# Start-up of the mixer phase: order of the first loads, zeroing of the product buffer, and the first Pool steps

A Trainium2 kernel in raw Bass, reviewed for correctness before it was run.

## The reference

~~~python
import numpy as np
import jax
import jax.numpy as jnp
def _softmax(x, axis=-1):
    return jax.nn.softmax(x, axis=axis)
def _gelu(x):
    return jax.nn.gelu(x, approximate=True)
def _silu(x):
    return jax.nn.silu(x)
def _sigmoid(x):
    return jax.nn.sigmoid(x)
def _layernorm(x, axis=-1, eps=1e-05):
    m = jnp.mean(x, axis=axis, keepdims=True)
    v = jnp.var(x, axis=axis, keepdims=True)
    return (x - m) / jnp.sqrt(v + eps)
def _scatter_add(tgt, idx, src, axis=0):
    return tgt.at[idx].add(src)
def _segment_sum(src, seg, n):
    return jax.ops.segment_sum(src, seg, n)
kernel_name = 'mk_flamingo_gated_d1_seqx_r4_9703c6'
def setup_inputs(seed: int=0):
    np.random.seed(seed)
    _w = jnp.asarray
    def _rec_inputs():
        import jax
        import jax.numpy as jnp
        _rk = jax.random.key(seed)
        x = 0.0003765 + 1 * jax.random.normal(jax.random.fold_in(_rk, 1), (8, 256, 512), jnp.float32)
        _lenS = 256 - jax.random.randint(jax.random.fold_in(_rk, 7), (8,), 0, max(1, 256 // 4) + 1, jnp.int32)
        _lenS2 = 256 - jax.random.randint(jax.random.fold_in(_rk, 8), (8,), 0, max(1, 256 // 4) + 1, jnp.int32)
        _ctx_2048P = jax.random.normal(jax.random.fold_in(_rk, 11), (8, 16, 512), jnp.float32)
        _ctx_2048c = jax.random.dirichlet(jax.random.fold_in(_rk, 511), 0.3 * jnp.ones((16,), jnp.float32), (8, 256))
        _ctx_2048t = jnp.einsum('bsk,bkd->bsd', _ctx_2048c, _ctx_2048P)
        _ctx_2048t = _ctx_2048t * jax.lax.rsqrt(jnp.mean(jnp.square(_ctx_2048t)) + 1e-12) * 0.953939
        ctx_2048 = -0.000292821 + 1.00034 * (_ctx_2048t + 0.3 * jax.random.normal(jax.random.fold_in(_rk, 611), (8, 256, 512), jnp.float32))
        _g = jax.random.normal(jax.random.fold_in(_rk, 9001), (2, 1), jnp.float32)
        _g = jnp.sign(_g) * jnp.maximum(jnp.abs(_g), 1.0) + (_g == 0) * 1.0
        g_xattn = _g[0]
        g_ffn = _g[1]
        return (x, ctx_2048, g_xattn, g_ffn)
    x, ctx_2048, g_xattn, g_ffn = _rec_inputs()
    def _L0_xattn_setup():
        import jax, jax.numpy as jnp
        import numpy as np
        key = jax.random.key(seed)
        k1, k2, k3, k4, k5 = jax.random.split(key, 5)
        B, D_MODEL, L = (2, 256, 512)
        HEAD_DIM = 8
        H = D_MODEL // HEAD_DIM
        return {'k': jax.random.normal(k1, (B, D_MODEL, L), dtype=jnp.float32), 'v': jax.random.normal(k2, (B, D_MODEL, L), dtype=jnp.float32), 'q': jax.random.normal(k3, (B, D_MODEL, L), dtype=jnp.float32), 'ssm_kernel': jax.random.normal(k4, (H, L), dtype=jnp.float32), 'D': jax.random.normal(k5, (H,), dtype=jnp.float32), 'head_dim': HEAD_DIM}
    _L0_xattn_all = _L0_xattn_setup()
    _L0_xattn_in = {k: v for k, v in _L0_xattn_all.items() if k in ('ssm_kernel', 'D')}
    del _L0_xattn_all
    def _L0_ffn_setup():
        import jax, jax.numpy as jnp
        import numpy as np
        N_BLOCKS = 6
        DIM = 512
        HIDDEN = 4 * DIM
        LN_EPS = 1e-05
        W_SCALE = 0.02
        def _block(x, w1, b1, w2, b2):
            h = jax.nn.gelu(jnp.einsum('bsd,hd->bsh', x, w1) + b1, approximate=False)
            return jnp.einsum('bsh,dh->bsd', h, w2) + b2 + x
        def _layernorm(x, g, b):
            mu = jnp.mean(x, axis=-1, keepdims=True)
            var = jnp.mean(jnp.square(x - mu), axis=-1, keepdims=True)
            return (x - mu) * jax.lax.rsqrt(var + LN_EPS) * g + b
        key = jax.random.key(seed)
        ks = jax.random.split(key, 4)
        x = jax.random.normal(ks[0], (4, 512, DIM), dtype=jnp.float32)
        W1 = jax.random.normal(ks[1], (N_BLOCKS, HIDDEN, DIM), dtype=jnp.float32) * W_SCALE
        B1 = jnp.zeros((N_BLOCKS, HIDDEN), dtype=jnp.float32)
        W2 = jax.random.normal(ks[2], (N_BLOCKS, DIM, HIDDEN), dtype=jnp.float32) * W_SCALE
        B2 = jnp.zeros((N_BLOCKS, DIM), dtype=jnp.float32)
        LN_G = jnp.ones((N_BLOCKS - 1, DIM), dtype=jnp.float32)
        LN_B = jnp.zeros((N_BLOCKS - 1, DIM), dtype=jnp.float32)
        return {'x': x, 'W1': W1, 'B1': B1, 'W2': W2, 'B2': B2, 'LN_G': LN_G, 'LN_B': LN_B}
    _L0_ffn_all = _L0_ffn_setup()
    _L0_ffn_in = {k: v for k, v in _L0_ffn_all.items() if k in ('W1', 'B1', 'W2', 'B2', 'LN_G', 'LN_B')}
    del _L0_ffn_all
    return {'x': x, 'ctx_2048': ctx_2048, 'g_xattn': g_xattn, 'g_ffn': g_ffn, 'L0_xattn_ssm_kernel': _L0_xattn_in['ssm_kernel'], 'L0_xattn_D': _L0_xattn_in['D'], 'L0_ffn_W1': _L0_ffn_in['W1'], 'L0_ffn_B1': _L0_ffn_in['B1'], 'L0_ffn_W2': _L0_ffn_in['W2'], 'L0_ffn_B2': _L0_ffn_in['B2'], 'L0_ffn_LN_G': _L0_ffn_in['LN_G'], 'L0_ffn_LN_B': _L0_ffn_in['LN_B']}
def reference(x, ctx_2048, g_xattn, g_ffn, L0_xattn_ssm_kernel, L0_xattn_D, L0_ffn_W1, L0_ffn_B1, L0_ffn_W2, L0_ffn_B2, L0_ffn_LN_G, L0_ffn_LN_B):
    import jax
    import jax.numpy as jnp
    def _L0_xattn_ref(k, v, q, ssm_kernel, D, head_dim):
        import jax, jax.numpy as jnp
        import numpy as np
        B, HD, L = k.shape
        H = HD // head_dim
        fft_size = 2 * L
        k_ = k.reshape(B, H, head_dim, L)
        v_ = v.reshape(B, H, head_dim, L)
        q_ = q.reshape(B, H, head_dim, L)
        kv = jnp.einsum('bhil,bhjl->bijhl', k_, v_)
        kv_f = jnp.fft.rfft(kv, n=fft_size)
        kernel_f = jnp.fft.rfft(ssm_kernel, n=fft_size)
        y = jnp.fft.irfft(kv_f * kernel_f, n=fft_size)[..., :L]
        out = y + kv * D[None, None, None, :, None]
        out = jnp.einsum('bijhl,bhil->bjhl', out, q_)
        out = jnp.transpose(out, (0, 2, 1, 3)).reshape(B, H * head_dim, L)
        return out.astype(k.dtype)
    def _L0_ffn_ref(x, W1, B1, W2, B2, LN_G, LN_B):
        import jax, jax.numpy as jnp
        import numpy as np
        N_BLOCKS = 6
        DIM = 512
        HIDDEN = 4 * DIM
        LN_EPS = 1e-05
        W_SCALE = 0.02
        def _block(x, w1, b1, w2, b2):
            h = jax.nn.gelu(jnp.einsum('bsd,hd->bsh', x, w1) + b1, approximate=False)
            return jnp.einsum('bsh,dh->bsd', h, w2) + b2 + x
        def _layernorm(x, g, b):
            mu = jnp.mean(x, axis=-1, keepdims=True)
            var = jnp.mean(jnp.square(x - mu), axis=-1, keepdims=True)
            return (x - mu) * jax.lax.rsqrt(var + LN_EPS) * g + b
        for i in range(N_BLOCKS):
            x = _block(x, W1[i], B1[i], W2[i], B2[i])
            if i < N_BLOCKS - 1:
                x = _layernorm(x, LN_G[i], LN_B[i])
        return x
    x = x + jnp.tanh(g_xattn[0]) * _L0_xattn_ref(ctx_2048, ctx_2048, _layernorm(x, axis=-1), L0_xattn_ssm_kernel, L0_xattn_D, 8)
    x = x + jnp.tanh(g_ffn[0]) * _L0_ffn_ref(_layernorm(x, axis=-1), L0_ffn_W1, L0_ffn_B1, L0_ffn_W2, L0_ffn_B2, L0_ffn_LN_G, L0_ffn_LN_B)
    return x
_drawn_inputs = setup_inputs
def setup_inputs(seed=0):
    import zlib
    import numpy as np
    out = dict(_drawn_inputs(seed))
    spreads = {'L0_ffn_B1': (0.0, 0.8),
     'L0_ffn_B2': (0.0, 0.8),
     'L0_ffn_LN_G': (1.0, 0.6),
     'L0_ffn_LN_B': (0.0, 0.8)}
    factors = {'L0_ffn_W1': 4.605, 'L0_ffn_W2': 4.52}
    for name, (base, spread) in spreads.items():
        noise = np.random.default_rng([zlib.crc32(name.encode()), seed]).standard_normal(out[name].shape)
        drawn = base * np.exp(spread * noise) if base else spread * noise
        out[name] = jnp.asarray(drawn.astype(out[name].dtype))
    for name, factor in factors.items():
        out[name] = (out[name] * factor).astype(out[name].dtype)
    return out
~~~

## The kernel before

This version passed the check below.

Parts that the change does not touch are left out, as marked.

~~~python
from contextlib import ExitStack
import concourse.bass as bass
from concourse import mybir
P = 128
F32 = mybir.dt.float32
F32R = mybir.dt.float32r
ALU = mybir.AluOpType
ACT = mybir.ActivationFunctionType
AX_X = mybir.AxisListType.X
def free_view(tensor, offset, dims):
    whole = tensor[:]
    return bass.AP(tensor=whole.tensor, offset=whole.offset + offset, ap=[list(whole.ap[0])] + dims)
def flat(ap):
    return ap.rearrange("a p n -> p (a n)")
def flat_free(ap):
    return ap.rearrange("p a n -> p (a n)")
def mixer_mlp_kernel(nc, x, ctx_in, gates, taps, skip, weights, bias1, bias2, gamma, beta, out):
    NT, _, D = x.shape
    NL, NH = weights.shape[0], weights.shape[1]
    HEADS = taps.shape[0]
    LC = D // P
    NB, R = 8, 8
    ND = 4
    PAIRS = ND * NB * R + NB * R // 2
    WRAP = R + ND
    TERMS, SPAN = 2 * ND, R + ND - 1
    NG, GT = 4, NT // 4
    EPS = 1e-5
    PAD = P
    RESIDENT = 3 * NH // 4
    PIECES = ((0, 3), (1, 2))
    WSLOTS = 4
    CREDIT = 2
    y1_dram = nc.dram_tensor("mixed_scratch", (NT, P, D), F32, kind="Internal").ap()
    taps_dram = nc.dram_tensor("padded_taps_scratch", (HEADS, PAD + D), F32, kind="Internal").ap()
    with ExitStack() as ctx:
        def sb(name, shape, dt=F32, scope=ctx):
            return scope.enter_context(nc.sbuf_tensor(name, shape, dt))
        def sem(name):
            return ctx.enter_context(nc.semaphore(name))
        w1_hi, w1_lo, w2_hi, w2_lo = ([None] * NH for _ in range(4))
        early = {}
        def hold_weights(lo, hi, scope, tag):
            for name, table in (("w1_hi", w1_hi), ("w1_lo", w1_lo), ("w2_hi", w2_hi), ("w2_lo", w2_lo)):
                part = sb(f"{name}_{tag}", [P, hi - lo, D], F32R, scope)
                early.setdefault(id(table), part)
                for t in range(lo, hi):
                    table[t] = part[:, t - lo, :]
        def half_tile(table, t):
            return flat_free(early[id(table)][:, bass.ds(t, 1), :])
        hold_weights(0, RESIDENT, ctx, "a")
        xres = sb("xres", [P, NT, D])
        wstage = sb("wstage", [P, WSLOTS, D])
        ident = sb("ident", [P, P])
        b1 = sb("b1", [P, NL * NH])
        gate = sb("gate", [P, 2])
        gate_tanh = sb("gate_tanh", [P, 2])
        half_power = sb("half_power", [P, NT - GT])
        dma_const = sem("dma_const")
        dma_taps_in = sem("dma_taps_in")
        dma_taps_out = sem("dma_taps_out")
        dma_x = [sem(f"dma_x{i}") for i in range(4)]
        dma_c = [sem(f"dma_c{i}") for i in range(2)]
        dma_g = [sem(f"dma_g{i}") for i in range(2)]
        dma_wa = [sem(f"dma_wa{i}") for i in range(2)]
        dma_w = [sem(f"dma_w{i}") for i in range(WSLOTS)]
        dma_y1 = [sem(f"dma_y1_{i}") for i in range(4)]
        dma_vec = sem("dma_vec")
        dma_base = sem("dma_base")
        dma_out = sem("dma_out")
        ident_ready = sem("ident_ready")
        const_ready = sem("const_ready")
        wait_taken = sem("wait_taken")
        tanh_ready = sem("tanh_ready")
        taps_zero = sem("taps_zero")
        taps_ready = sem("taps_ready")
        dve_chain = sem("dve_chain")
        pool_chain = sem("pool_chain")
        stats1 = sem("stats1")
        st1_ready = sem("st1_ready")
        terms_added = sem("terms_added")
        terms_summed = sem("terms_summed")
        mix_copied = sem("mix_copied")
        rstd1 = sem("rstd1")
        qn_ready = sem("qn_ready")
        in_turned = sem("in_turned")
        qT_ready = sem("qT_ready")
        cT_ready = sem("cT_ready")
        pairs_ready = sem("pairs_ready")
        conv_done = sem("conv_done")
        y_used = sem("y_used")
        mix_ready = sem("mix_ready")
        out_turned = sem("out_turned")
        y1_ready = sem("y1_ready")
        stats2 = sem("stats2")
        rstd2 = sem("rstd2")
        x_ready = sem("x_ready")
        w_hi_ready = sem("w_hi_ready")
        w_ready = sem("w_ready")
        x_turned = sem("x_turned")
        xT_hi_ready = sem("xT_hi_ready")
        xT_ready = sem("xT_ready")
        mm1_done = sem("mm1_done")
        gelu_done = sem("gelu_done")
        h_ready = sem("h_ready")
        mm2_done = sem("mm2_done")
        biased = sem("biased")
        acc_free = sem("acc_free")
        sumsq = sem("sumsq")
        stats3 = sem("stats3")
        scaled = sem("scaled")
        fin_ready = sem("fin_ready")
        def standalone(eng):
            eng.sem_inc(wait_taken, 1)
        MM2 = NH - 1 + GT
        def rstd_chain(pool, link, mean, var, ve, tmp, rstd, nmr):
            standalone(pool)
            link(pool.tensor_scalar(ve, var, EPS, None, ALU.add))
            link(pool.tensor_tensor(rstd, ve, half_power[:, 0:ve.shape[-1]], ALU.pow))
            link(pool.tensor_tensor(tmp, rstd, rstd, ALU.mult))
            link(pool.tensor_tensor(tmp, tmp, ve, ALU.mult))
            standalone(pool)
            link(pool.tensor_scalar(tmp, tmp, -0.5, 1.5, ALU.mult, ALU.add))
            link(pool.tensor_tensor(rstd, rstd, tmp, ALU.mult))
            link(pool.tensor_tensor(tmp, mean, rstd, ALU.mult))
            standalone(pool)
            return pool.tensor_scalar(nmr, tmp, -1.0, None, ALU.mult)
        CH = 7
        def linker(eng, chain, base):
            n = [0]
            def link(ins):
                n[0] += 1
                ins.then_inc(chain, 1)
                eng.wait_ge(chain, base + n[0])
            return link, n
        with ExitStack() as scope:
            taps_sb = sb("taps_sb", [HEADS, PAD + D], F32, scope)
            skip_sb = sb("skip_sb", [HEADS, 1], F32, scope)
            ca = sb("ca", [P, 2, D], F32, scope)
            qn = sb("qn", [P, 2, D], F32, scope)
            qT = sb("qT", [P, 2, LC, 2, NB, WRAP], F32, scope)
            cT = sb("cT", [P, LC, 2, NB, WRAP], F32, scope)
            pairs = sb("pairs", [P, 2, LC, PAIRS], F32, scope)
            lags = sb("lags", [P, 2, D], F32, scope)
            prod = sb("prod", [P, 2, TERMS, 2, NB, SPAN], F32, scope)
            summed = sb("summed", [P, 2, 2, NB, SPAN], F32, scope)
            mixT = sb("mixT", [P, 2, LC, P], F32, scope)
            st1 = sb("st1", [P, NT, 6], F32, scope)
            mv1 = sb("mv1", [P, NT, 2], F32, scope)
            ln1 = sb("ln1", [P, 4, NT], F32, scope)
            st2 = sb("st2", [P, GT, 6], F32, scope)
            mv2 = sb("mv2", [P, GT, 2], F32, scope)
            ln2 = sb("ln2", [P, 4, GT], F32, scope)
            ps_y = scope.enter_context(nc.psum_tensor("ps_y", [P, 4, 512], F32))
            ps_q = scope.enter_context(nc.psum_tensor("ps_q", [P, LC, P], F32))
            ps_c = scope.enter_context(nc.psum_tensor("ps_c", [P, LC, P], F32))
            ps_o = scope.enter_context(nc.psum_tensor("ps_o", [P, LC * P], F32))
            ps_s = scope.enter_context(nc.psum_tensor("ps_s", [P, 512], F32))
            ROW = 2 * NB * SPAN
            BUF = TERMS * ROW
            def toeplitz(head):
                first = taps_dram[bass.ds(head, 1), 1:1 + P]
                return bass.AP(tensor=first.tensor, offset=first.offset, ap=[[1, P], [1, D]])
            def xtile(T):
                return flat_free(xres[:, bass.ds(T, 1), :])
            HPG = 2 * RESIDENT * GT // NT
            def halves(k):
                return [divmod(m, 2) for m in range(HPG * k // GT, HPG * (k + 1) // GT)]
            def last_two(T):
                return isinstance(T, int) and T >= NT - 2
            def over_tiles(eng, tile):
                tile(0, 0, True, False)
                with eng.Fori(0, NT // GT - 1) as i:
                    for k in range(1, GT):
                        tile(i, k, True, False)
                    tile(i + 1, 0, True, True)
                for k in range(1, GT):
                    tile(NT // GT - 1, k, k < GT - 1, False)
            block = scope.enter_context(nc.Block())
            @block.sync
            def _(sp):
                sp.dma_start(taps_sb[:, PAD:], taps).then_inc(dma_taps_in, 16)
                sp.dma_start(skip_sb[:], skip).then_inc(dma_taps_in, 16)
                for g in range(NG):
                    sp.dma_start(xres[:, GT * g:GT * g + GT, :], x[GT * g:GT * g + GT].rearrange("t p d -> p t d")
                                 ).then_inc(dma_x[g], 16)
                    if g == 0:
                        for k in range(2):
                            sp.dma_start(ca[:, k, :], ctx_in[k]).then_inc(dma_c[k], 16)
                        sp.wait_ge(taps_ready, 1)
                        sp.dma_start(taps_dram, taps_sb[:]).then_inc(dma_taps_out, 16)
                        sp.dma_start(gate[:], bass.AP(tensor=gates.tensor, offset=0, ap=[[0, P], [1, 2]])
                                     ).then_inc(dma_const, 16)
                        sp.dma_start(b1[:], bias1).then_inc(dma_const, 16)
                        sp.wait_ge(dma_taps_out, 16)
                        for h in range(2):
                            sp.dma_start(lags[:, h, :], toeplitz(h)).then_inc(dma_g[h], 16)
                def tile(i, k, ahead, _):
                    T = GT * i + k
                    if not last_two(T):
                        sp.wait_ge(in_turned, T + 1)
                        sp.dma_start(ca[:, k % 2, :], flat(ctx_in[bass.ds(T + 2, 1)])).then_inc(dma_c[k % 2], 16)
                    for t, half in halves(k):
                        m = HPG * i + 2 * t + half
                        sp.wait_ge(w_ready, m + 1)
                        sp.dma_start(wstage[:, half, :],
                                     flat(weights[0, bass.ds(HPG // 2 * i + t, 1), half])
                                     ).then_inc(dma_wa[half], 16)
                    if ahead:
                        for h in range(2):
                            sp.wait_ge(conv_done, 4 * T + 2 * h + 2)
                            sp.dma_start(lags[:, h, :], toeplitz(2 * T + 2 + h)).then_inc(dma_g[h], 16)
                    sp.wait_ge(y1_ready, T + 1)
                    sp.dma_start(flat(y1_dram[bass.ds(T, 1)]), xtile(T)).then_inc(dma_y1[k], 16)
                over_tiles(sp, tile)
            @block.tensor
            def _(pe):
                def turn_in(i, k, T, first=False):
                    if not first:
                        pe.wait_ge(qT_ready, T)
                    pe.wait_ge(dma_c[k % 2], 32 * i + 16 * (k // 2) + 16)
                    for c in range(LC):
                        pe.transpose(ps_c[:, c, :], ca[:, k % 2, c * P:(c + 1) * P], ident[:])
                    pe.wait_ge(qn_ready, T + 1)
                    for c in range(LC):
                        last = pe.transpose(ps_q[:, c, :], qn[:, k % 2, c * P:(c + 1) * P], ident[:])
                    last.then_inc(in_turned, 1)
                def conv(T, h, piece):
                    if piece == 0:
                        pe.wait_ge(pairs_ready, 2 * T + h + 1)
                        pe.wait_ge(dma_g[h], 16 * T + 16)
                    pe.wait_ge(y_used, 4 * T + 2 * h + piece + 1)
                    for s, lt in enumerate(PIECES[piece]):
                        for mt in range(lt + 1):
                            last = pe.matmul(ps_y[:, 2 * piece + s, 0:PAIRS],
                                             lags[:, h, (lt - mt) * P:(lt - mt + 1) * P], pairs[:, h, mt, :],
                                             start=(mt == 0), stop=(mt == lt))
                    last.then_inc(conv_done, 1)
                def add_terms(T, n_in_tile):
                    pe.wait_ge(y_used, 4 * T + n_in_tile + 3)
                    buf = (n_in_tile % 2) * BUF
                    for a in range(TERMS):
                        pe.matmul(ps_s[:, 0:2 * NB * R], ident[:], free_view(prod, buf + a * ROW, [[SPAN, 2 * NB], [1, R]]),
                                  start=(a == 0), stop=False, skip_group_check=True)
                    for d in range(1, ND):
                        last = pe.matmul(free_view(ps_s, 0, [[R, 2 * NB], [1, d]]), ident[:],
                                         free_view(prod, buf + (ND + d) * ROW + R, [[SPAN, 2 * NB], [1, d]]),
                                         start=False, stop=(d == ND - 1), skip_group_check=True)
                    last.then_inc(terms_added, 1)
                def turn_out(T, k):
                    pe.wait_ge(mix_ready, 3 * T + 3)
                    pe.wait_ge(mix_copied, T + 1)
                    for c in range(LC):
                        last = pe.transpose(ps_o[:, c * P:(c + 1) * P], mixT[:, k % 2, c, :], ident[:])
                    last.then_inc(out_turned, 1)
                def tile(i, k, ahead, _):
                    T = GT * i + k
                    conv(T, 0, 1)
                    conv(T, 1, 0)
                    conv(T, 1, 1)
                    if ahead:
                        conv(T + 1, 0, 0)
                    add_terms(T, 3)
                    if not last_two(T):
                        turn_in(i + (k + 2) // GT, (k + 2) % GT, T + 2)
                    turn_out(T, k)
                pe.wait_ge(ident_ready, 1)
                turn_in(0, 0, 0, first=True)
                turn_in(0, 1, 1)
                conv(0, 0, 0)
                over_tiles(pe, tile)
            @block.scalar
            def _(act):
# ... lines 274 to 293 left out
                def tile(i, k, ahead, group_done):
                    T = GT * i + k
# ... lines 296 to 300 left out
                    if not last_two(T):
                        spread(T + 2, k + 2, False)
                        if not (isinstance(T, int) and T >= NT - 3):
                            normalise(T + 3, k + 3)
                    for t, half in halves(k):
                        m = HPG * i + 2 * t + half
                        act.wait_ge(dma_wa[half], 16 * (HPG // 2 * i + t + 1))
                        standalone(act)
                        act.activation(half_tile((w1_hi, w2_hi)[half], HPG // 2 * i + t),
                                       wstage[:, half, :], ACT.Copy).then_inc(w_hi_ready, 1)
                    if group_done:
                        second_norm(i - 1)
                act.wait_ge(dma_const, 32)
                act.activation(gate_tanh[:], gate[:], ACT.Tanh).then_inc(tanh_ready, 1)
                act.wait_ge(rstd1, 1)
                normalise(0, 0)
                normalise(1, 1)
                spread(0, 0, True)
                normalise(2, 2)
                spread(1, 1, False)
                act.wait_ge(rstd1, 2)
                over_tiles(act, tile)
                second_norm(NT // GT - 1)
            @block.gpsimd
            def _(pool):
                def head_pairs(T, h, first):
                    pool.wait_ge(cT_ready, T + 1)
                    if not first:
                        pool.wait_ge(conv_done, 4 * T - 2 + 2 * h)
                    for lt in range(LC):
                        at = (lt * 2 + h) * NB * WRAP
                        pool.tensor_tensor(free_view(pairs, (h * LC + lt) * PAIRS, [[NB * R, ND], [R, NB], [1, R]]),
                                           free_view(cT, at, [[0, ND], [WRAP, NB], [1, R]]),
                                           free_view(cT, at, [[1, ND], [WRAP, NB], [1, R]]), ALU.mult)
                    at = h * NB * WRAP
                    pool.tensor_tensor(free_view(pairs, h * LC * PAIRS + ND * NB * R,
                                                 [[PAIRS, LC], [R // 2, NB], [1, R // 2]]),
                                       free_view(cT, at, [[2 * NB * WRAP, LC], [WRAP, NB], [1, R // 2]]),
                                       free_view(cT, at + ND, [[2 * NB * WRAP, LC], [WRAP, NB], [1, R // 2]]),
                                       ALU.mult).then_inc(pairs_ready, 1)
                def first_rstd(link, lo, hi):
                    rstd_chain(pool, link, mv1[:, lo:hi, 0], mv1[:, lo:hi, 1],
                               *[ln1[:, r, lo:hi] for r in range(4)]).then_inc(rstd1, 1)
                def second_rstd(i):
                    link, n = linker(pool, pool_chain, 2 * CH + CH * i)
                    pool.wait_ge(stats2, GT * i + GT)
                    rstd_chain(pool, link, mv2[:, :, 0], mv2[:, :, 1], *[ln2[:, r, :] for r in range(4)]
                               ).then_inc(rstd2, 1)
                    assert n[0] == CH
                def tile(i, k, ahead, group_done):
                    T = GT * i + k
                    if ahead:
                        head_pairs(T + 1, 0, False)
                    if group_done:
                        second_rstd(i - 1)
                    if ahead:
                        head_pairs(T + 1, 1, False)
                    for t, half in halves(k):
                        m = HPG * i + 2 * t + half
                        pool.wait_ge(w_hi_ready, m + 1)
                        pool.tensor_tensor(half_tile((w1_lo, w2_lo)[half], HPG // 2 * i + t),
                                           wstage[:, half, :],
                                           half_tile((w1_hi, w2_hi)[half], HPG // 2 * i + t).bitcast(F32),
                                           ALU.subtract).then_inc(w_ready, 1)
                pool.memset(taps_sb[:, 0:PAD], 0.0).then_inc(taps_zero, 1)
                pool.memset(half_power[:], -0.5).then_inc(const_ready, 1)
                pool.memset(ident[:], 0.0).then_inc(const_ready, 1)
                pool.wait_ge(const_ready, 2)
                pool.affine_select(out=ident[:], in_=ident[:], compare_op=ALU.not_equal, fill=1.0, base=0,
                                   pattern=[[-1, P]], channel_multiplier=1).then_inc(ident_ready, 1)
                pool.sem_inc(w_ready, CREDIT)
                link, n = linker(pool, pool_chain, 0)
                pool.wait_ge(stats1, 1)
                first_rstd(link, 0, GT)
                head_pairs(0, 0, True)
                pool.wait_ge(stats1, 2)
                first_rstd(link, GT, NT)
                head_pairs(0, 1, True)
                over_tiles(pool, tile)
                second_rstd(NT // GT - 1)
            @block.vector
            def _(dve):
                def first_stats(lo, hi):
                    for T in range(lo, hi):
                        if T % GT == 0:
                            dve.wait_ge(dma_x[T // GT], 16)
                        last = dve.bn_stats(st1[:, T, :], xres[:, T, :])
                    last.then_inc(st1_ready, 1)
                    dve.wait_ge(st1_ready, 1 if lo == 0 else 2)
                    for T in range(lo, hi):
                        last = dve.bn_aggr(mv1[:, T, :], st1[:, T, :])
                    last.then_inc(stats1, 1)
                def products(T, k, h, piece):
                    n_in_tile = 2 * h + piece
                    dve.wait_ge(conv_done, 4 * T + n_in_tile + 1)
                    for s, lt in enumerate(PIECES[piece]):
                        y_at = (2 * piece + s) * 512
                        q_at = (((k % 2) * LC + lt) * 2 + h) * NB * WRAP
                        p_at = piece * BUF + s * NB * SPAN
                        dve.tensor_tensor(free_view(prod, p_at, [[ROW, ND], [SPAN, NB], [1, R]]),
                                          free_view(ps_y, y_at, [[NB * R, ND], [R, NB], [1, R]]),
                                          free_view(qT, q_at, [[1, ND], [WRAP, NB], [1, R]]), ALU.mult)
                        dve.tensor_tensor(free_view(prod, p_at + (ND + 1) * ROW + 1,
                                                    [[ROW + 1, ND - 1], [SPAN, NB], [1, R]]),
                                          free_view(ps_y, y_at + NB * R, [[NB * R, ND - 1], [R, NB], [1, R]]),
                                          free_view(qT, q_at, [[0, ND - 1], [WRAP, NB], [1, R]]), ALU.mult)
                        last = dve.tensor_tensor(free_view(prod, p_at + ND * ROW, [[SPAN, NB], [R // 2, 2], [1, R // 2]]),
                                                 free_view(ps_y, y_at + ND * NB * R,
                                                           [[R // 2, NB], [0, 2], [1, R // 2]]),
                                                 free_view(qT, q_at + ND, [[WRAP, NB], [R // 2, 2], [1, R // 2]]),
                                                 ALU.mult)
                    last.then_inc(y_used, 1)
                def add_terms(parity, piece):
                    dve.tensor_reduce(free_view(summed, parity * ROW, [[1, ROW]]),
                                      free_view(prod, piece * BUF, [[1, ROW], [ROW, TERMS]]), AX_X, ALU.add
                                      ).then_inc(terms_summed, 1)
                def fold(T, k, c, h, piece):
                    dve.wait_ge(terms_summed, 3 * T + c)
                    at = (k + c) % 2 * ROW
                    lt0, lt1 = PIECES[piece]
                    m_at = ((k % 2) * LC + lt0) * P + h * NB * R
                    m_step = (lt1 - lt0) * P
                    over = SPAN - R
                    dve.tensor_tensor(free_view(mixT, m_at, [[m_step, 2], [R, NB], [1, over]]),
                                      free_view(summed, at, [[NB * SPAN, 2], [SPAN, NB], [1, over]]),
                                      free_view(summed, at + R, [[NB * SPAN, 2], [SPAN, NB], [1, over]]), ALU.add)
                    dve.tensor_copy(free_view(mixT, m_at + over, [[m_step, 2], [R, NB], [1, R - over]]),
                                    free_view(summed, at + over, [[NB * SPAN, 2], [SPAN, NB], [1, R - over]])
                                    ).then_inc(mix_ready, 1)
                def reduce_piece(T, k, c, n_in_tile):
                    if not (isinstance(T, int) and 3 * T + c <= 2):
                        dve.wait_ge(mix_ready, 3 * T + c - 2)
                    dve.wait_ge(y_used, 4 * T + n_in_tile + 3)
                    add_terms((k + c) % 2, n_in_tile % 2)
                def tile(i, k, ahead, group_done):
                    T = GT * i + k
                    if not (isinstance(T, int) and T == 0):
                        dve.wait_ge(terms_added, T)
                    products(T, k, 0, 1)
                    reduce_piece(T, k, 2, 1)
                    products(T, k, 1, 0)
                    fold(T, k, 2, 0, 1)
                    reduce_piece(T, k, 3, 2)
                    products(T, k, 1, 1)
                    fold(T, k, 3, 1, 0)
                    if ahead:
                        dve.wait_ge(qT_ready, T + 2)
                        products(T + 1, k + 1, 0, 0)
                        reduce_piece(T + 1, k + 1, 1, 0)
                    if group_done:
                        dve.wait_ge(rstd2, i)
                    dve.wait_ge(out_turned, T + 1)
                    dve.scalar_tensor_tensor(out=xtile(T), in0=ps_o[:], scalar=gate_tanh[:, 0:1], in1=xtile(T),
                                             op0=ALU.mult, op1=ALU.add).then_inc(y1_ready, 1)
                    if ahead:
                        fold(T + 1, k + 1, 1, 0, 0)
                    dve.wait_ge(y1_ready, T + 1)
                    standalone(dve)
                    dve.bn_stats(st2[:, k, :], xtile(T)).then_inc(dve_chain, 1)
                    dve.wait_ge(dve_chain, T + 1)
                    standalone(dve)
                    dve.bn_aggr(mv2[:, k, :], st2[:, k, :]).then_inc(stats2, 1)
                dve.wait_ge(dma_taps_in, 32)
                dve.wait_ge(taps_zero, 1)
                dve.tensor_tensor(taps_sb[:, PAD:PAD + 1], taps_sb[:, PAD:PAD + 1], skip_sb[:], ALU.add
                                  ).then_inc(taps_ready, 1)
                first_stats(0, GT)
                dve.memset(prod[:], 0.0).then_inc(y_used, 2)
                first_stats(GT, NT)
                dve.wait_ge(y_used, 2)
                dve.wait_ge(qT_ready, 1)
                products(0, 0, 0, 0)
                reduce_piece(0, 0, 1, 0)
                fold(0, 0, 1, 0, 0)
                dve.wait_ge(tanh_ready, 1)
                over_tiles(dve, tile)
        with ExitStack() as scope:
            hold_weights(RESIDENT, NH, scope, "b")
            xT_hi = sb("xT_hi", [P, LC, 512], F32R, scope)
            xT_lo = sb("xT_lo", [P, LC, 512], F32R, scope)
            h_full = sb("h_full", [P, 2, 512], F32, scope)
            h_hi = sb("h_hi", [P, 2, 512], F32R, scope)
            h_lo = sb("h_lo", [P, 2, 512], F32R, scope)
            vec = sb("vec", [P, 3, D], F32, scope)
            st3 = sb("st3", [P, GT, 6], F32, scope)
            mv3 = sb("mv3", [P, GT, 2], F32, scope)
            ln3 = sb("ln3", [P, 4, GT], F32, scope)
            acc = scope.enter_context(nc.psum_tensor("acc", [P, GT, 512], F32))
            ps_h = scope.enter_context(nc.psum_tensor("ps_h", [P, 2, 512], F32))
            ps_t = scope.enter_context(nc.psum_tensor("ps_t", [P, 2, 512], F32))
            block = scope.enter_context(nc.Block())
            HALVES = 2 * NH
            EARLY = 2 * RESIDENT
            def stage_value(layer, s):
                if isinstance(layer, int) and layer == 0:
                    return 16 * ((s - EARLY) // WSLOTS + 1)
                return 16 * ((HALVES - EARLY) // WSLOTS + (HALVES // WSLOTS) * (layer - 1) + s // WSLOTS + 1)
            def weight_lo_on(eng, L, t):
                for half, hi, lo in ((0, w1_hi, w1_lo), (1, w2_hi, w2_lo)):
                    s = 2 * t + half
                    eng.wait_ge(w_hi_ready, HALVES * L + s + 1)
                    eng.tensor_tensor(lo[t], wstage[:, s % WSLOTS, :], hi[t].bitcast(F32), ALU.subtract
                                      ).then_inc(w_ready, 1)
            @block.sync
            def _(sp):
                def load_vectors(L, norm):
                    sp.dma_start(vec[:, 0, :], across(bias2, L)).then_inc(dma_vec, 16)
                    if norm:
                        sp.dma_start(vec[:, 1, :], across(gamma, L)).then_inc(dma_vec, 16)
                        sp.dma_start(vec[:, 2, :], across(beta, L)).then_inc(dma_vec, 16)
                def across(table, L):
                    row = table[bass.ds(L, 1)]
                    return bass.AP(tensor=row.tensor, offset=row.offset, ap=[[0, P], [1, D]])
                def load_half(L, s, wait):
                    if wait:
                        sp.wait_ge(w_ready, CREDIT + HALVES * L + s - WSLOTS + 1)
                    sp.dma_start(wstage[:, s % WSLOTS, :], flat(weights[bass.ds(L, 1), s // 2, s % 2])
                                 ).then_inc(dma_w[s % WSLOTS], 16)
                for s in range(EARLY, HALVES):
                    load_half(0, s, s - EARLY >= WSLOTS)
                    if s == EARLY + 2:
                        load_vectors(0, True)
                def layer(L, last_norm):
                    for s in range(HALVES):
                        load_half(L + 1, s, True)
                    sp.wait_ge(x_ready, NT * (L + 2))
                    load_vectors(L + 1, not last_norm)
                with sp.Fori(0, NL - 2) as L:
                    layer(L, False)
                layer(NL - 2, True)
                sp.wait_ge(w_ready, CREDIT + HALVES * NL)
                for g in range(NG):
                    if g:
                        sp.wait_ge(fin_ready, GT * g)
                    sp.dma_start(wstage[:, :, :], y1_dram[GT * g:GT * g + GT].rearrange("t p d -> p t d")
                                 ).then_inc(dma_base, 16)
                    sp.wait_ge(fin_ready, GT * g + GT)
                    sp.dma_start(out[GT * g:GT * g + GT].rearrange("t p d -> p t d"), xres[:, GT * g:GT * g + GT, :]
                                 ).then_inc(dma_out, 16)
                sp.wait_ge(dma_out, 16 * NG)
            @block.tensor
            def _(pe):
# ... lines 543 to 551 left out
                def up(L, n, g, t):
                    if g == 0:
                        pe.wait_ge(w_ready, CREDIT + HALVES * L + 2 * t + 1)
                    for c in range(LC):
                        if t == 0:
# ... lines 557 to 563 left out
                def down(L, n, g, t, tiles):
                    if g == 0:
                        pe.wait_ge(w_ready, CREDIT + HALVES * L + 2 * t + 2)
                    pe.wait_ge(h_ready, NH * n + t + 1)
                    for j in tiles:
# ... lines 569 to 597 left out
                with pe.Fori(0, NL - 1) as L:
                    for g in range(NG):
                        group(L, g, True)
                for g in range(NG):
                    group(NL - 1, g, g < NG - 1)
            @block.scalar
            def _(act):
# ... lines 605 to 644 left out
                with act.Fori(0, NL - 1) as L:
                    for g in range(NG):
                        group(L, g, True, g == NG - 1)
                for g in range(NG):
                    group(NL - 1, g, g < NG - 1, False)
            @block.vector
            def _(dve):
# ... lines 652 to 676 left out
                def group(L, g, more, reload, norm):
# ... lines 678 to 692 left out
                    if norm:
# ... lines 694 to 697 left out
                        last.then_inc(stats3, 1)
                dve.sem_inc(acc_free, GT)
                for c in range(LC):
                    input_lo(0, c)
# ... lines 702 to 705 left out
                with dve.Fori(0, NL - 1) as L:
                    for g in range(NG):
                        group(L, g, True, g == NG - 1, True)
                for g in range(NG):
                    group(NL - 1, g, g < NG - 1, False, False)
            @block.gpsimd
            def _(pool):
                base = 2 * CH + NG * CH
                per = CH + 2
                def group(L, g, norm):
# ... lines 716 to 726 left out
                    if g == NG - 1:
                        pool.wait_ge(w_ready, CREDIT + HALVES * (L + 1) + 2 * NH - 4)
                        weight_lo_on(pool, L + 1, NH - 2)
                        weight_lo_on(pool, L + 1, NH - 1)
# ... lines 731 to 749 left out
                with pool.Fori(0, NL - 1) as L:
                    for g in range(NG):
                        group(L, g, True)
                for g in range(NG):
                    group(NL - 1, g, False)
def kernel(**inputs):
# ... lines 756 to 761 left out
    B, S, D = x.shape
    R, NT = 8, B * S // 128
# ... lines 764 to 766 left out
    NL, H, _ = w1.shape
    LC, NH = D // 128, H // 128
# ... lines 769 to 784 left out
    args = [nc.dram_tensor(k, v.shape, _mybir.dt.float32, kind="ExternalInput").ap() for k, v in arrays.items()]
    args.append(nc.dram_tensor("mixed_out", (NT, 128, D), _mybir.dt.float32, kind="ExternalOutput").ap())
# ... lines 787 to 791 left out
~~~

## The change

The change shortens the time before the first mixing tile. The input loads are queued ahead of the wait for the taps round trip through DRAM, so the statistics no longer wait behind it. The zero fill of `prod` moves from the Vector engine to the otherwise idle Pool engine under its own semaphore `prod_zero`, and the two starting credits of `y_used` come from a plain `sem_inc`. Pool also forms both heads' pairs of tile 0 before it waits for the statistics of the later tiles.

~~~diff
--- before.py
+++ after.py
@@ -72,8 +72,9 @@
         const_ready = sem("const_ready")
         wait_taken = sem("wait_taken")
         tanh_ready = sem("tanh_ready")
         taps_zero = sem("taps_zero")
+        prod_zero = sem("prod_zero")
         taps_ready = sem("taps_ready")
         dve_chain = sem("dve_chain")
         pool_chain = sem("pool_chain")
         stats1 = sem("stats1")
@@ -186,16 +187,17 @@
                                  ).then_inc(dma_x[g], 16)
                     if g == 0:
                         for k in range(2):
                             sp.dma_start(ca[:, k, :], ctx_in[k]).then_inc(dma_c[k], 16)
+                    if g == 1:
                         sp.wait_ge(taps_ready, 1)
                         sp.dma_start(taps_dram, taps_sb[:]).then_inc(dma_taps_out, 16)
                         sp.dma_start(gate[:], bass.AP(tensor=gates.tensor, offset=0, ap=[[0, P], [1, 2]])
                                      ).then_inc(dma_const, 16)
                         sp.dma_start(b1[:], bias1).then_inc(dma_const, 16)
-                        sp.wait_ge(dma_taps_out, 16)
-                        for h in range(2):
-                            sp.dma_start(lags[:, h, :], toeplitz(h)).then_inc(dma_g[h], 16)
+                sp.wait_ge(dma_taps_out, 16)
+                for h in range(2):
+                    sp.dma_start(lags[:, h, :], toeplitz(h)).then_inc(dma_g[h], 16)
                 def tile(i, k, ahead, _):
                     T = GT * i + k
                     if not last_two(T):
                         sp.wait_ge(in_turned, T + 1)
@@ -367,16 +369,17 @@
                 pool.memset(ident[:], 0.0).then_inc(const_ready, 1)
                 pool.wait_ge(const_ready, 2)
                 pool.affine_select(out=ident[:], in_=ident[:], compare_op=ALU.not_equal, fill=1.0, base=0,
                                    pattern=[[-1, P]], channel_multiplier=1).then_inc(ident_ready, 1)
+                pool.memset(prod[:], 0.0).then_inc(prod_zero, 1)
                 pool.sem_inc(w_ready, CREDIT)
                 link, n = linker(pool, pool_chain, 0)
                 pool.wait_ge(stats1, 1)
                 first_rstd(link, 0, GT)
                 head_pairs(0, 0, True)
+                head_pairs(0, 1, True)
                 pool.wait_ge(stats1, 2)
                 first_rstd(link, GT, NT)
-                head_pairs(0, 1, True)
                 over_tiles(pool, tile)
                 second_rstd(NT // GT - 1)
             @block.vector
             def _(dve):
@@ -463,12 +466,12 @@
                 dve.wait_ge(dma_taps_in, 32)
                 dve.wait_ge(taps_zero, 1)
                 dve.tensor_tensor(taps_sb[:, PAD:PAD + 1], taps_sb[:, PAD:PAD + 1], skip_sb[:], ALU.add
                                   ).then_inc(taps_ready, 1)
+                dve.sem_inc(y_used, CREDIT)
                 first_stats(0, GT)
-                dve.memset(prod[:], 0.0).then_inc(y_used, 2)
                 first_stats(GT, NT)
-                dve.wait_ge(y_used, 2)
+                dve.wait_ge(prod_zero, 1)
                 dve.wait_ge(qT_ready, 1)
                 products(0, 0, 0, 0)
                 reduce_piece(0, 0, 1, 0)
                 fold(0, 0, 1, 0, 0)
~~~

## The check

The check is the build for the chip, then a run in the instruction-level simulator with its race detector on. The run must end, and the outputs must be finite and agree with the reference within bounds. The ways it can end:

A. it passes
B. a data race: two accesses to the same memory (SBUF, PSUM or DRAM) that nothing orders, a PSUM bank conflict among them
C. a semaphore race: a wait that different increments can meet, or an increment or clear that is not ordered with a wait and can change what the wait sees
D. deadlock or hang: instructions wait on each other for ever, whether the build finds the cycle, the simulator stops, or the run times out
E. NaN or inf turns up in an output or on the way
F. wrong values: finite, but they differ from the reference by more than the check allows
G. a read of memory that was never written or still holds another tile's data, or an access out of bounds
H. the build refuses the kernel: no space, an operand or instruction that the hardware rules do not allow, or a check of the builder such as low-precision accumulation
I. the chip stops the program with an error

## The review, before the run

Shapes used below: NT = 16, GT = 4, NG = 4, TERMS = 8, SPAN = 11.

**`prod` (riskiest, since its zero fill changed engine).** Pool writes it once: `pool.memset(prod[:], 0.0).then_inc(prod_zero, 1)`. The first Vector access is `products(0, 0, 0, 0)`, which follows `dve.wait_ge(prod_zero, 1)`. That wait orders both the overwrite and the `tensor_reduce` that reads the zero margins.

TensorE reads `prod` only in `add_terms(T, 3)`, after `y_used >= 4T + 6`. The zero margins it reads were written by Pool, so the order is transitive: memset, `prod_zero`, Vector wait, products, `y_used`, TensorE wait. For T = 0 the value 6 needs 2 credits and four `products` calls, all issued after the `prod_zero` wait. No path reaches `prod` earlier.

**`y_used` counts.** The old memset gave 2 on completion; `dve.sem_inc(y_used, CREDIT)` gives 2, since `CREDIT = 2`. `conv` waits for 4T + 2h + piece + 1: 1, 2, 3, 4 for tile 0. The first two are met by credits, the third by `products(0,0,0)`. `reduce_piece(0, 0, 1, 0)` waits for 3, which is 2 + 1.

The credits can now arrive before the zero fill ends. They only license `conv` to write `ps_y`, which nobody has used yet, and `conv` does not touch `prod`.

Only the Vector engine increments `y_used`. The first product increment needs `conv_done >= 1`, which itself needs a credit, so increments cannot change places. The dropped `dve.wait_ge(y_used, 2)` guarded only the Vector engine's own memset. `pool.sem_inc(w_ready, CREDIT)` and `dve.sem_inc(acc_free, GT)` already have the same form.

**Sync queue and deadlock.** After x groups 0 and 1 the queue waits for `taps_ready`. That needs `dma_taps_in` 32 (the first two DMAs) and `taps_zero` (Pool's first instruction). The Vector engine raises `taps_ready` before any `dma_x` wait, so there is no cycle. Groups 2 and 3 follow without a wait.

`sp.wait_ge(dma_taps_out, 16)` still precedes both `toeplitz` reads of `taps_dram`. Each `dma_g[h]` still gets 16 for tile 0, matching `16 * T + 16`. `dma_const` still reaches 32 for the tanh. The `in_turned`, `w_ready` and `conv_done` waits in `tile` come after all of this, as before.

**Pool order.** `head_pairs(0, 1, True)` now runs before `stats1 >= 2`. It needs only `cT_ready >= 1`, from `spread(0, 0, True)`. ScalarE reaches that after `rstd1 >= 1` and two normalisations, not after `rstd1 >= 2`.

`pairs_ready` still counts head 0 then head 1. Whatever of `cT` or `pairs` the later spread waits on is released earlier, not withheld. Tiles 0 to 2 are normalised from the first statistics group; `act.wait_ge(rstd1, 2)` still precedes the rest.

**`pool_chain`.** Each `rstd_chain` makes 7 links. The two first calls reach 14 = 2 * CH in the same sequence, and `head_pairs` makes none, so the bases of `second_rstd` and the second block hold. The calls use disjoint columns of `ln1`.

**Other.**
- `half_power` and `ident` stay behind `const_ready` 2; TensorE still waits for `ident_ready`.
- `st1` is ordered by `st1_ready` 1 and 2. Nothing there relied on the removed memset.
- Pool may write SBUF, and `prod` is SBUF. The same full view was accepted by a memset on Vector: 2816 contiguous fp32 values per partition.
- One more semaphore is far from the 256 on the core, of which some are reserved.
- Arithmetic, dtypes and layouts are unchanged, so the numerics are those of the version before.

**Least trusted place:** the transitive order from Pool's zero fill to TensorE's read of the `prod` margins, together with the early `y_used` credits. The line `dve.wait_ge(prod_zero, 1)` closes it.

Chances: A 0.93, B 0.02, C 0.015, D 0.015, E 0.003, F 0.005, G 0.004, H 0.006, I 0.002.

Forecast: A

## The result

The version passed the check.

## Which parts matter

Each of these was run through the same check:

- the change without its part at lines 195 to 197 (from `sp.wait_ge(dma_taps_out, 16)`) of the kernel before: passed the check
- the change without its part at lines 371 to 371 (from `pool.sem_inc(w_ready, CREDIT)`) of the kernel before: deadlocked ("DeadlockException: Deadlock detected! / simulate(): machine quiescent with 47 timeline(s) still parked — deadlock: /   core 0 I-1015: parked on SemWait { wait: SyncWait { sync_type: semaphore, id: 135, ant_name: Some("terms_added"), wait_mode: sem_ge_imm, wait_value: Some(1), wait_reg: None }, receive_overhead_ns: 8 }")
- the change without its part at lines 467 to 470 (from `first_stats(0, GT)`) of the kernel before: failed with a data race ("RaceCondition: Single-core race (core 0) / WRITE(prod) without proper synchronization with prior op WRITE(prod) which is Pool instruction #10, but this WRITE is only synchronized with Pool instructions through #5. / Prior Instruction I-1334 :  PL Memset out=[dt.float32@prod_set:[[2816, 128], [1, 2816]]] mode=Const constant=0  update:S[prod_zero]++1")

## Why

**Zero fill of `prod`, now on Pool.** Pool signals the fill's completion with `pool.memset(prod[:], 0.0).then_inc(prod_zero, 1)`. The Vector engine touches `prod` only after `dve.wait_ge(prod_zero, 1)`, first in `products(0, 0, 0, 0)`. TensorE reads it in `add_terms(T, 3)`, behind `y_used` at 4T + 6. For tile 0 that is 6: two credits plus four `products` calls, all placed after the Vector wait.

Two runs show that the parts of this move belong together.

- Without the Vector part, the old `dve.memset(prod[:], 0.0)` returns and the `prod_zero` wait goes, while Pool still fills. That failed with a race between two writes of `prod`, the earlier being the Pool memset.
  - The tool says the later write "is only synchronized with Pool instructions through #5". The fill is #10. #5 is the `taps_zero` memset, which comes before the two other memsets and the affine select.
  - That fits the Vector memset as the second writer, since before it Vector has waited on Pool only through `taps_zero`.
- Without the Pool memset, nothing increments `prod_zero`. The run deadlocked.
  - Vector stops at `dve.wait_ge(prod_zero, 1)`, before its first `products`. So `y_used` stays at its two credits.
  - TensorE passes `conv(0, 0, 0)` and piece 1 of head 0, which need 1 and 2. It stops at `conv(T, 1, 0)` of tile 0, which needs 3. `add_terms` follows that line, so `terms_added` stays 0.
  - The printed waiter wants `terms_added` at 1. The message does not name its engine. Vector's own waits on `terms_added` come after the `prod_zero` wait, so it is a later link in the chain, not the cause.

**Starting credits.** `dve.sem_inc(y_used, CREDIT)` gives 2, as the old memset did. The credits may come before the fill ends. They only let `conv` write `ps_y`, which is unused then, and `conv` does not touch `prod`. Three credits would let `conv(0, 1, 0)` overwrite the `ps_y` banks of piece 0 before Vector had read them; one would delay `conv(0, 0, 1)` until the first `products`, and Vector would then stop at the wait for 3 in `reduce_piece(0, 0, 1, 0)` and TensorE at `conv(0, 1, 0)` (neither was run).

**Taps round trip.** The Vector engine raises `taps_ready` before it waits for any x group, so the Sync wait in the `g == 1` branch closes no cycle. `sp.wait_ge(dma_taps_out, 16)` still precedes the `toeplitz` reads of `taps_dram`. The run without the dedent of that wait and the `lags` loads passed, so their place after the last x load is not needed for correctness. Dropping the wait itself would leave the read of `taps_dram` unordered with its write (not run).

**Pool order.** `head_pairs(0, 1, True)` needs `cT_ready` at 1. ScalarE calls `spread(0, 0, True)` after `act.wait_ge(rstd1, 1)` and before `act.wait_ge(rstd1, 2)`, so Pool has already supplied what it needs. Placed before the first `first_rstd`, it would wait for an increment that depends on a later Pool instruction (not run). `head_pairs` makes no links, so `pool_chain` still reaches 2 * CH = 14.

**Not settled.** No run removes the `prod_zero` wait alone. Vector's next wait, `dve.wait_ge(qT_ready, 1)`, already depends on Pool's first `rstd1`, which follows the fill in Pool order. Whether the race detector would accept that path instead is unknown. The Pool reorder and the credit line were not run apart, and the bodies of `normalise` and `spread` are left out.

## On a chip

The pass says nothing about the time saved, and no chip run is shown. On order, the Trainium skill's GPSIMD page says that a Pool instruction completes only when all eight cores have finished, so waiting on the memset's own semaphore is a sound form there too; that rests on the page, not on a measurement of this kernel.

## The review in hindsight

The forecast was right. The deciding step was to trace `prod` from the Pool memset through `prod_zero`, the Vector wait, the products and `y_used` to TensorE, and then to ask separately what the early credits license. Counting 1, 2 and 3 for `conv` on tile 0 showed that credits alone reach only `ps_y`. The runs bear out the focus on this area: two of the three reverted parts concern `prod`, and both failed.

The review treats `dve.wait_ge(prod_zero, 1)` as the line that closes the question. It does not mention that the `qT_ready` wait after it already follows Pool's `rstd1`, so the wait may not be the only ordering. That does not affect the forecast.

## What to carry to other kernels

When an initial fill moves to another engine, account for four things together: the fill, its semaphore, the consumer's wait, and any credits the old fill carried. Here, keeping the old fill beside the new one without the wait on `prod_zero` raced, and leaving out the new fill deadlocked its waiter. If credits are split from the fill, list what each credit licenses and check that none of it touches the buffer still being filled. A deadlock message may print a waiter far down the chain, so trace back to the first wait that is never met; here it was on a semaphore that nothing increments.
